# A change to a kernel

A Trainium2 kernel in Tile for eight cores. Each change is traced through the code before it is run; then its result is given, and at the end why.

## The inputs

From the reference program:

~~~python
kernel_name = 'mk_macaron_d1_jaxref_r8_d07b52'
~~~

The reference program's inputs, by name, type and shape, before any split over the cores:

~~~text
L0_attn_x: bfloat16 [4, 1024, 128]
L0_attn_w_qkv: bfloat16 [128, 384]
L0_attn_w_proj: bfloat16 [128, 128]
L0_ffn_router_w: bfloat16 [128, 14]
L0_ffn_rms_w: bfloat16 [14, 128]
L0_ffn_w1: bfloat16 [14, 128, 256]
L0_ffn_w2: bfloat16 [14, 256, 128]
L0_ffn_rms_w_s: bfloat16 [2, 128]
L0_ffn_w1_s: bfloat16 [2, 128, 256]
L0_ffn_w2_s: bfloat16 [2, 256, 128]
~~~

## The kernel

This version passes the check below.

~~~python
import math
import ml_dtypes
import numpy as np
import concourse.bass as bass
from concourse import mybir
from concourse.libnrt import PhysicalAddress, get_dma_mask_from_physical, logical_to_physical_core_id
F32 = mybir.dt.float32
BF16 = mybir.dt.bfloat16
U32 = mybir.dt.uint32
ACT = mybir.ActivationFunctionType
ALU = mybir.AluOpType
AX = mybir.AxisListType
EPS = 1e-5
RMS_EPS = 1.1920929e-07
GATE_EPS = 1e-9
NODE = 128
CHIP = 8
H, DH = 16, 8
SCALE = DH ** -0.5
def input_shard_spec():
    return {"L0_attn_x": (("core_a", "core_b"), None, None)}
def _bf(a):
    return np.asarray(a, np.float32).astype(ml_dtypes.bfloat16)
def _split3(v):
    v = np.asarray(v, np.float64)
    hi = _bf(v).astype(np.float64)
    mid = _bf(v - hi).astype(np.float64)
    lo = _bf(v - hi - mid).astype(np.float64)
    return hi, mid, lo
def _tables():
    slopes = np.array([2.0 ** (-0.5 * (i + 1)) for i in range(H)]) / SCALE
    hi, mid, lo = _split3(slopes)
    kc = np.zeros((2, 128, 8, 2, 64), np.float32)
    qc = np.zeros((2, 128, 512), np.float32)
    mk = np.zeros((2, 128, 64), np.float32)
    sc = np.zeros((128, 8), np.float32)
    u = np.arange(512)
    for par in range(2):
        tok_own = 2 * u + par
        tok_peer = 2 * u + 1 - par
        for r in range(4):
            for s, tok in enumerate((tok_own, tok_peer)):
                t2 = tok.reshape(8, 64)
                for j in range(3):
                    kc[par, 32 * r + 8 + j, :, s, :] = 8 * (t2 // 8)
                    kc[par, 32 * r + 11 + j, :, s, :] = t2 % 8
            for j in range(2):
                qc[par, 32 * r + 14 + j] = 128 * (u // 64) + 64
        w = np.arange(64)
        ktok = np.concatenate([2 * w + par, 2 * w + 1 - par])
        qtok = 2 * w + par
        mk[par] = (ktok[:, None] <= qtok[None, :])
    for g in range(4):
        for r in range(4):
            h = 4 * g + r
            for j in range(2):
                sc[32 * r + 8 + 3 * j, g] = hi[h]
                sc[32 * r + 9 + 3 * j, g] = mid[h]
                sc[32 * r + 10 + 3 * j, g] = lo[h]
                sc[32 * r + 14 + j, 4 + g] = -(hi, mid)[j][h]
    sel = np.zeros((128, 128), np.float32)
    for r in range(4):
        sel[32 * r + 8, 32 * r:32 * r + 32] = 1.0
    return kc.reshape(2, 128, 1024), qc, mk, sc, sel
def kernel(tc, ins, outs):
    nc = tc.nc
    x_in = ins["L0_attn_x"]
    out = outs[0]
    kc_np, qc_np, mk_np, sc_np, sel_np = _tables()
    kc_d = nc.inline_tensor(_bf(kc_np), name="kc_tab")
    qc_d = nc.inline_tensor(_bf(qc_np), name="qc_tab")
    mk_d = nc.inline_tensor(_bf(mk_np), name="mk_tab")
    sc_d = nc.inline_tensor(sc_np, name="sc_tab")
    sel_d = nc.inline_tensor(_bf(sel_np), name="sel_tab")
    idf_d = nc.inline_tensor(np.eye(128, dtype=np.float32), name="idf_tab")
    idb_d = nc.inline_tensor(_bf(np.eye(128)), name="idb_tab")
    misc_np = np.zeros((128, 24), np.float32)
    misc_np[:, 0:14] = np.arange(14)[None, :]
    misc_np[:, 16:18] = -0.5
    misc_np[:, 18:20] = -0.5
    misc_d = nc.inline_tensor(misc_np, name="misc_tab")
    gd = [nc.dram_tensor("gates_dram%d" % s, [14, 256], BF16) for s in range(2)]
    par = nc.sync.partition_id() % 2
    with (
        tc.sbuf_pool(name="const", bufs=1) as cp,
        tc.sbuf_pool(name="big", bufs=1) as bp,
        tc.sbuf_pool(name="work", bufs=2) as wp,
        tc.sbuf_pool(name="abuf", bufs=4) as ap_,
        tc.psum_pool(name="pz", bufs=2) as pz,
        tc.psum_pool(name="pacc", bufs=2) as pacc,
        tc.psum_pool(name="pm", bufs=2) as pm,
    ):
        xt = bp.tile([128, 4, 128], BF16, name="xt")
        xv = x_in[0].rearrange("(t p two) d -> two p t d", two=2, p=128)
        nc.sync.dma_start(xt[:], xv[bass.ds(par, 1)].squeeze(0))
        idf = cp.tile([128, 128], F32, name="idf")
        nc.scalar.dma_start(idf[:], idf_d[:])
        misc = cp.tile([128, 24], F32, name="misc")
        nc.scalar.dma_start(misc[:], misc_d[:])
        rw_b = cp.tile([128, 14], BF16, name="rw_b")
        nc.scalar.dma_start(rw_b[:], ins["L0_ffn_router_w"][:])
        rms_b = cp.tile([16, 128], BF16, name="rms_b")
        nc.sync.dma_start(rms_b[0:2, :], ins["L0_ffn_rms_w_s"][:])
        nc.sync.dma_start(rms_b[2:16, :], ins["L0_ffn_rms_w"][:])
        idb = cp.tile([128, 128], BF16, name="idb")
        nc.sync.dma_start(idb[:], idb_d[:])
        w1 = bp.tile([128, 16, 256], BF16, name="w1")
        w2 = bp.tile([128, 16, 2, 128], BF16, name="w2")
        nc.sync.dma_start(w1[:, 0:2], ins["L0_ffn_w1_s"][:].rearrange("e d f -> d e f"))
        nc.sync.dma_start(w2[:, 0:2], ins["L0_ffn_w2_s"][:].rearrange("e (p c) d -> p e c d", c=2))
        for a, b in ((0, 4), (4, 10), (10, 14)):
            nc.sync.dma_start(w1[:, 2 + a:2 + b], ins["L0_ffn_w1"][a:b].rearrange("e d f -> d e f"))
            nc.sync.dma_start(w2[:, 2 + a:2 + b], ins["L0_ffn_w2"][a:b].rearrange("e (p c) d -> p e c d", c=2))
        wqkv = bp.tile([128, 3, 4, 4, 8], BF16, name="wqkv")
        nc.sync.dma_start(wqkv[:], ins["L0_attn_w_qkv"][:].rearrange("d (t g r k) -> d t g r k", t=3, g=4, r=4))
        wpj = bp.tile([128, 4, 128], BF16, name="wpj")
        nc.gpsimd.memset(wpj[:], 0.0)
        wpv = ins["L0_attn_w_proj"][:].rearrange("(g r k) n -> r k g n", g=4, r=4)
        for r in range(4):
            nc.scalar.dma_start(wpj[32 * r:32 * r + 8], wpv[r])
        kc = bp.tile([128, 2, 512], BF16, name="kc")
        nc.sync.dma_start(kc[:], kc_d[:].rearrange("two p (s n) -> two p s n", s=2)[bass.ds(par, 1)].squeeze(0))
        qc = bp.tile([128, 512], BF16, name="qc")
        nc.sync.dma_start(qc[:], qc_d[:][bass.ds(par, 1)].squeeze(0))
        mk = cp.tile([128, 64], BF16, name="mk")
        nc.sync.dma_start(mk[:], mk_d[:][bass.ds(par, 1)].squeeze(0))
        sc = cp.tile([128, 8], F32, name="sc")
        nc.scalar.dma_start(sc[:], sc_d[:])
        sel = cp.tile([128, 128], BF16, name="sel")
        nc.scalar.dma_start(sel[:], sel_d[:])
        rw32 = cp.tile([128, 14], F32, name="rw32")
        nc.vector.tensor_copy(rw32[:], rw_b[:])
        rmp = pm.tile([128, 16], BF16, name="rmp", tag="m")
        nc.tensor.transpose(rmp[:], rms_b[:], idb[0:16, 0:16])
        rmsT = cp.tile([128, 16], F32, name="rmsT")
        nc.vector.tensor_copy(rmsT[:], rmp[:])
        w1s = bp.tile([128, 16, 256], BF16, name="w1s")
        for e in range(16):
            if e < 4:
                nc.vector.tensor_scalar(w1s[:, e], w1[:, e], rmsT[:, e:e + 1], None, ALU.mult)
            else:
                nc.gpsimd.tensor_scalar(w1s[:, e], w1[:, e], rmsT[:, e:e + 1], None, ALU.mult)
        wqa = bp.tile([128, 2, 4, 4, 32], BF16, name="wqa")
        nc.gpsimd.memset(wqa[:], 0.0)
        for t in range(2):
            nc.gpsimd.tensor_copy(wqa[:, t, :, :, 0:8], wqkv[:, t])
        vaug = bp.tile([128, 8, 16, 32], BF16, name="vaug")
        nc.gpsimd.memset(vaug[:], 1.0)
        hall = bp.tile([128, 2, 4, 2, 64], BF16, name="hall")
        hown = bp.tile([128, 2, 256], BF16, name="hown")
        hpeer = bp.tile([128, 2, 256], BF16, name="hpeer")
        kaug = [bp.tile([128, 2, 512], BF16, name="kaug%d" % g) for g in range(4)]
        qaug = [bp.tile([128, 512], BF16, name="qaug%d" % g) for g in range(4)]
        x1 = bp.tile([128, 4, 128], F32, name="x1")
        x2 = bp.tile([128, 4, 128], F32, name="x2")
        obuf = bp.tile([128, 4, 4, 2, 128], BF16, name="obuf")
        nc.vector.memset(obuf[:], 0.0)
        def ln_stats(src, s):
            mv = wp.tile([128, 2, 2], F32, name="mv")
            for t in range(2):
                st = wp.tile([128, 6], F32, name="st%d" % t)
                nc.vector.bn_stats(st[:], src[:, 2 * s + t])
                nc.vector.bn_aggr(mv[:, t], st[:])
            return mv
        def ffn_norm(src, s):
            mv = ln_stats(src, s)
            ab = wp.tile([128, 2, 2], F32, name="ab")
            nc.vector.tensor_scalar(ab[:, 0], mv[:, :, 1], EPS, None, ALU.add)
            nc.vector.tensor_scalar(ab[:, 1], mv[:, :, 1], 1.0 + RMS_EPS, RMS_EPS * EPS, ALU.mult, ALU.add)
            pw = wp.tile([128, 2, 2], F32, name="pw")
            nc.gpsimd.tensor_tensor(pw[:], ab[:], misc[:, 16:20].rearrange("p (a b) -> p a b", a=2), ALU.pow)
            xs = wp.tile([128, 2, 128], F32, name="xs")
            for t in range(2):
                nc.vector.tensor_scalar(xs[:, t], src[:, 2 * s + t], mv[:, t, 0:1], pw[:, 1, t:t + 1], ALU.subtract, ALU.mult)
            ir = wp.tile([128, 2], F32, name="ir")
            nc.vector.tensor_tensor(ir[:], pw[:, 0], ab[:, 1], ALU.mult)
            nc.vector.tensor_tensor(ir[:], ir[:], pw[:, 1], ALU.mult)
            tp = pm.tile([128, 2, 128], F32, name="tp", tag="m")
            for t in range(2):
                nc.tensor.transpose(tp[:, t], xs[:, t], idf[:])
            h16 = wp.tile([128, 256], BF16, name="h16")
            nc.vector.tensor_copy(h16[:], tp[:])
            h32 = wp.tile([128, 256], F32, name="h32")
            nc.scalar.copy(h32[:], tp[:])
            return h16, h32, ir
        def gates(h32, ir, s):
            lp = pm.tile([128, 2, 14], F32, name="lp", tag="m")
            for t in range(2):
                nc.tensor.matmul(lp[:, t], h32[:, 128 * t:128 * t + 128], rw32[:], start=True, stop=True)
            lg = wp.tile([128, 2, 14], F32, name="lg")
            nc.vector.tensor_tensor(lg[:], lp[:], ir[:].unsqueeze(2).to_broadcast([128, 2, 14]), ALU.mult)
            m8 = wp.tile([128, 2, 8], F32, name="m8")
            i8 = wp.tile([128, 2, 8], U32, name="i8")
            for t in range(2):
                nc.vector.max(m8[:, t], lg[:, t])
                nc.vector.max_index(i8[:, t], m8[:, t], lg[:, t])
            idx = wp.tile([128, 2, 2], F32, name="idx")
            nc.vector.tensor_copy(idx[:], i8[:, :, 0:2])
            ee = wp.tile([128, 2, 2, 14], F32, name="ee")
            d = wp.tile([128, 2, 14], F32, name="d")
            nc.vector.tensor_tensor(d[:], lg[:], m8[:, :, 0:1].to_broadcast([128, 2, 14]), ALU.subtract)
            th = wp.tile([128, 2, 14], F32, name="th")
            nc.scalar.activation(th[:], d[:], ACT.Tanh, scale=0.5)
            nc.vector.tensor_scalar(th[:], th[:], -1.0, 1.0, ALU.mult, ALU.add)
            rc = wp.tile([128, 2, 14], F32, name="rc")
            nc.vector.reciprocal(rc[:], th[:])
            nc.vector.tensor_scalar(ee[:, 0], rc[:], 2.0, -1.0, ALU.mult, ALU.add)
            io = misc[:, 0:14].unsqueeze(1).to_broadcast([128, 2, 14])
            o1 = wp.tile([128, 2, 14], F32, name="o1")
            o2 = wp.tile([128, 2, 14], F32, name="o2")
            nc.vector.tensor_tensor(o1[:], io, idx[:, :, 0:1].to_broadcast([128, 2, 14]), ALU.is_equal)
            nc.vector.tensor_tensor(o2[:], io, idx[:, :, 1:2].to_broadcast([128, 2, 14]), ALU.is_equal)
            nc.vector.tensor_tensor(o1[:], o1[:], o2[:], ALU.add)
            nc.vector.tensor_tensor(ee[:, 1], ee[:, 0], o1[:], ALU.mult)
            sm = wp.tile([128, 2, 2], F32, name="sm")
            nc.vector.tensor_reduce(sm[:], ee[:], AX.X, ALU.add)
            dn = wp.tile([128, 2], F32, name="dn")
            nc.vector.scalar_tensor_tensor(dn[:], sm[:, 0], GATE_EPS, sm[:, 1], ALU.mult, ALU.add)
            nc.vector.reciprocal(dn[:], dn[:])
            gt = wp.tile([128, 2, 14], F32, name="gt")
            nc.vector.tensor_tensor(gt[:], ee[:, 1], dn[:].unsqueeze(2).to_broadcast([128, 2, 14]), ALU.mult)
            gp = pm.tile([14, 2, 128], F32, name="gp", tag="m")
            for t in range(2):
                nc.tensor.transpose(gp[:, t], gt[:, t], idf[:])
            gT = wp.tile([14, 256], BF16, name="gT")
            nc.vector.tensor_copy(gT[:], gp[:])
            nc.sync.dma_start(gd[s][:], gT[:])
            G = wp.tile([128, 14, 256], BF16, name="G")
            nc.sync.dma_start(G[:, 0:6], gd[s][0:6].partition_broadcast(128))
            nc.sync.dma_start(G[:, 6:14], gd[s][6:14].partition_broadcast(128))
            return G
        def ffn(src, s, emit):
            h16, h32, ir = ffn_norm(src, s)
            G = gates(h32, ir, s)
            y = pacc.tile([128, 2, 128], F32, name="y", tag="acc")
            for k in range(8):
                z = pz.tile([128, 2, 2, 256], F32, name="z", tag="z")
                for e in range(2):
                    for c in range(2):
                        nc.tensor.matmul(z[:, e, c], w1s[:, 2 * k + e, c::2], h16[:], start=True, stop=True)
                a = ap_.tile([128, 2, 2, 256], BF16, name="a")
                nc.scalar.activation(a[:], z[:], ACT.Silu)
                if k:
                    a2 = ap_.tile([128, 2, 2, 256], BF16, name="a2")
                    gv = G[:, 2 * k - 2:2 * k].unsqueeze(2).to_broadcast([128, 2, 2, 256])
                    nc.vector.tensor_tensor(a2[:], a[:], gv, ALU.mult)
                    a = a2
                for t in range(2):
                    for e in range(2):
                        for c in range(2):
                            nc.tensor.matmul(
                                y[:, t], a[:, e, c, 128 * t:128 * t + 128], w2[:, 2 * k + e, c],
                                start=(k == 0 and t == 0 and e == 0 and c == 0), stop=(k == 7 and e == 1 and c == 1),
                                skip_group_check=True,
                            )
            emit(y)
        def attn_h(s):
            mv = ln_stats(x1, s)
            va = wp.tile([128, 2], F32, name="va")
            nc.vector.tensor_scalar(va[:], mv[:, :, 1], EPS, None, ALU.add)
            rs = wp.tile([128, 2], F32, name="rs")
            nc.gpsimd.tensor_tensor(rs[:], va[:], misc[:, 16:18], ALU.pow)
            hn = wp.tile([128, 2, 128], BF16, name="hn")
            for t in range(2):
                nc.vector.tensor_scalar(hn[:, t], x1[:, 2 * s + t], mv[:, t, 0:1], rs[:, t:t + 1], ALU.subtract, ALU.mult)
            tp = pm.tile([128, 256], BF16, name="tpb", tag="m")
            for t in range(2):
                nc.tensor.transpose(tp[:, 128 * t:128 * t + 128], hn[:, t], idb[:])
            nc.vector.tensor_copy(hown[:, s], tp[:])
            nc.gpsimd.tensor_copy(hall[:, s, :, 0], hown[:, s].rearrange("p (a n) -> p a n", a=4))
        def phys(logical):
            return logical_to_physical_core_id(logical, 0, trn_type="TRN2")
        def engines(src, dst, n, skip=0):
            free = get_dma_mask_from_physical(src, dst)
            got = [e for e in range(16) if free >> e & 1][skip:skip + n]
            assert len(got) == n, (src, dst, free)
            return sum(1 << e for e in got)
        def send_peer(cc, s):
            for arm in tc.SwitchCoreId([mybir.EngineType.Pool], n=NODE):
                me = arm.pa.phys
                base = arm.logical - arm.logical % CHIP
                peer = phys(base + ((arm.logical % CHIP) ^ 1))
                pa = PhysicalAddress.from_phys(peer)
                cc.remote_dma(
                    hpeer[:, s], hown[:, s], remote_sem=cc.sems[s], pid=pa.pnc, routing_id=pa.rid,
                    dma_engine_mask=engines(me, peer, 8),
                )
            cc.wait_inc(cc.sems[s], 8, acquire=[hpeer[:, s]])
        def send_root(cc, s, fin):
            for arm in tc.SwitchCoreId([mybir.EngineType.Pool], n=NODE):
                me = arm.pa.phys
                rank = arm.logical % CHIP
                root = phys(arm.logical - rank)
                pa = PhysicalAddress.from_phys(root)
                for t in range(2):
                    cc.remote_dma(
                        obuf[:, 2 * s + t, rank // 2, rank % 2], fin[:, t], remote_sem=cc.sems[2 + s], pid=pa.pnc, routing_id=pa.rid,
                        dma_engine_mask=engines(me, root, 4, 4 * t),
                    )
                if rank == 0:
                    cc.wait_inc(cc.sems[2 + s], 64, acquire=[obuf[:, 2 * s:2 * s + 2]])
        def qkv(s):
            nc.vector.tensor_copy(hall[:, s, :, 1], hpeer[:, s].rearrange("p (a n) -> p a n", a=4))
            for g in range(4):
                qp = pm.tile([128, 256], F32, name="qp", tag="m")
                nc.tensor.matmul(qp[:], wqa[:, 0, g].rearrange("d r k -> d (r k)"), hown[:, s], start=True, stop=True)
                nc.vector.scalar_tensor_tensor(qaug[g][:, 256 * s:256 * s + 256], qp[:], sc[:, g:g + 1], qc[:, 256 * s:256 * s + 256], ALU.add, ALU.add)
                kp = pm.tile([128, 512], F32, name="kp", tag="m")
                nc.tensor.matmul(kp[:], wqa[:, 1, g].rearrange("d r k -> d (r k)"), hall[:, s].rearrange("d a b n -> d (a b n)"), start=True, stop=True)
                nc.vector.scalar_tensor_tensor(kaug[g][:, s], kp[:], sc[:, 4 + g:5 + g], kc[:, s], ALU.add, ALU.add)
            vp = pm.tile([128, 4, 128], F32, name="vp", tag="m")
            for b in range(4):
                nc.tensor.matmul(vp[:, b], hall[:, s, b].rearrange("d a n -> d (a n)"), wqkv[:, 2].rearrange("d g r k -> d (g r k)"), start=True, stop=True)
            for b in range(4):
                nc.vector.tensor_copy(vaug[:, 4 * s + b, :, 0:8], vp[:, b].rearrange("p (h k) -> p h k", k=8))
        UNITS = (
            [[(0, 0, 256), (1, 64, 192), (3, 192, 64)], [(2, 128, 128)]],
            [[(0, 0, 256), (1, 0, 256)], [(2, 0, 256), (3, 0, 256)], [(4, 0, 256), (5, 64, 192), (7, 192, 64)], [(6, 128, 128)]],
        )
        def attn(s):
            oT = []
            for g in range(4):
                acc = pacc.tile([128, 256], F32, name="acc", tag="acc")
                nparts = sum(len(u) for u in UNITS[s])
                for rp in range(2):
                    cnt = 0
                    for unit in UNITS[s]:
                        S = pz.tile([128, 2, 512], F32, name="S", tag="z")
                        n = sum(w for _, _, w in unit)
                        for rr in range(2):
                            r = 2 * rp + rr
                            o = 0
                            for kb, q0, w in unit:
                                ks = kaug[g][32 * r:32 * r + 16, kb // 4, 128 * (kb % 4):128 * (kb % 4) + 128]
                                nc.tensor.matmul(
                                    S[:, rr, o:o + w], ks, qaug[g][32 * r:32 * r + 16, 256 * s + q0:256 * s + q0 + w],
                                    start=True, stop=True, tile_position=(32 * r, 0),
                                )
                                o += w
                        P = ap_.tile([128, 2, 512], BF16, name="P")
                        nc.scalar.activation(P[:, :, 0:n], S[:, :, 0:n], ACT.Exp, scale=SCALE)
                        o = 0
                        for kb, q0, w in unit:
                            if 256 * s + q0 == 64 * kb:
                                mb = mk[:].unsqueeze(1).to_broadcast([128, 2, 64])
                                nc.vector.tensor_tensor(P[:, :, o:o + 64], P[:, :, o:o + 64], mb, ALU.mult)
                            o += w
                        o = 0
                        for kb, q0, w in unit:
                            for rr in range(2):
                                r = 2 * rp + rr
                                nc.tensor.matmul(
                                    acc[32 * r:32 * r + 32, q0:q0 + w], vaug[:, kb, 4 * g + r], P[:, rr, o:o + w],
                                    start=(cnt == 0), stop=(cnt == nparts - 1), tile_position=(0, 32 * r), skip_group_check=True,
                                )
                            cnt += 1
                            o += w
                ab = wp.tile([128, 256], BF16, name="accs")
                nc.vector.tensor_copy(ab[:], acc[:])
                R = pm.tile([128, 256], F32, name="R", tag="m")
                nc.tensor.matmul(R[:], sel[:], ab[:], start=True, stop=True)
                rec = wp.tile([128, 256], F32, name="rec")
                nc.vector.reciprocal(rec[:], R[:])
                o_ = wp.tile([128, 256], BF16, name="oT%d" % g)
                nc.vector.tensor_tensor(o_[:], ab[:], rec[:], ALU.mult)
                oT.append(o_)
            for t in range(2):
                pp = pm.tile([128, 128], F32, name="pp", tag="m")
                for g in range(4):
                    nc.tensor.matmul(pp[:], oT[g][:, 128 * t:128 * t + 128], wpj[:, g], start=(g == 0), stop=(g == 3))
                nc.vector.tensor_tensor(x2[:, 2 * s + t], pp[:], x1[:, 2 * s + t], ALU.add)
        with tc.collective(
            replica_groups=[list(range(8))], shared_outs=[hpeer[:], obuf[:]], sems=4,
        ) as cc:
            for s in range(2):
                def emit1(y, s=s):
                    nc.vector.scalar_tensor_tensor(x1[:, 2 * s:2 * s + 2], y[:], 0.5, xt[:, 2 * s:2 * s + 2], ALU.mult, ALU.add)
                ffn(xt, s, emit1)
                attn_h(s)
                send_peer(cc, s)
            for s in range(2):
                qkv(s)
                attn(s)
            for s in range(2):
                fin = wp.tile([128, 2, 128], BF16, name="fin")
                def emit2(y, s=s, fin=fin):
                    nc.vector.scalar_tensor_tensor(fin[:], y[:], 0.5, x2[:, 2 * s:2 * s + 2], ALU.mult, ALU.add)
                ffn(x2, s, emit2)
                send_root(cc, s, fin)
        ov = out[:].rearrange("b (t p q) d -> p t b (q d)", t=4, q=2)
        for t in range(4):
            nc.sync.dma_start(ov[:, t], obuf[:, t].rearrange("p b q d -> p b (q d)"))
~~~

## The check

Each version is built for the chip and then run in the instruction-level simulator with its race detector on. The run must end, and the outputs must be finite and agree with the reference within bounds. A version can fail by a data race, a semaphore race, a deadlock, NaN or inf, wrong values, a read of memory that it has not written, or a refusal by the build. The simulator fills memory that was never written with NaN and refuses most reads of bytes that still belong to an earlier tile. Tile gives a tile its slot at its first write; tiles of one tag take their slots in the order in which the code first writes them, while other ready work may be reordered; a deadlock over slots is found when the kernel is built.

## Change 1, to the kernel above

~~~diff
--- before.py
+++ after.py
@@ -58,34 +58,31 @@
                 sc[32 * r + 9 + 3 * j, g] = mid[h]
                 sc[32 * r + 10 + 3 * j, g] = lo[h]
                 sc[32 * r + 14 + j, 4 + g] = -(hi, mid)[j][h]
-    sel = np.zeros((128, 128), np.float32)
-    for r in range(4):
-        sel[32 * r + 8, 32 * r:32 * r + 32] = 1.0
-    return kc.reshape(2, 128, 1024), qc, mk, sc, sel
+    return kc.reshape(2, 128, 1024), qc, mk, sc
 def kernel(tc, ins, outs):
     nc = tc.nc
     x_in = ins["L0_attn_x"]
     out = outs[0]
-    kc_np, qc_np, mk_np, sc_np, sel_np = _tables()
+    kc_np, qc_np, mk_np, sc_np = _tables()
     kc_d = nc.inline_tensor(_bf(kc_np), name="kc_tab")
     qc_d = nc.inline_tensor(_bf(qc_np), name="qc_tab")
     mk_d = nc.inline_tensor(_bf(mk_np), name="mk_tab")
     sc_d = nc.inline_tensor(sc_np, name="sc_tab")
-    sel_d = nc.inline_tensor(_bf(sel_np), name="sel_tab")
     idf_d = nc.inline_tensor(np.eye(128, dtype=np.float32), name="idf_tab")
     idb_d = nc.inline_tensor(_bf(np.eye(128)), name="idb_tab")
     misc_np = np.zeros((128, 24), np.float32)
     misc_np[:, 0:14] = np.arange(14)[None, :]
-    misc_np[:, 16:18] = -0.5
-    misc_np[:, 18:20] = -0.5
+    misc_np[:, 16:20] = -0.5
     misc_d = nc.inline_tensor(misc_np, name="misc_tab")
-    gd = [nc.dram_tensor("gates_dram%d" % s, [14, 256], BF16) for s in range(2)]
+    gd = [nc.dram_tensor("gates_dram%d" % s, [14, 256], BF16) for s in range(4)]
     par = nc.sync.partition_id() % 2
     with (
         tc.sbuf_pool(name="const", bufs=1) as cp,
         tc.sbuf_pool(name="big", bufs=1) as bp,
         tc.sbuf_pool(name="work", bufs=2) as wp,
-        tc.sbuf_pool(name="abuf", bufs=4) as ap_,
+        tc.sbuf_pool(name="abuf", bufs=12) as ap_,
+        tc.sbuf_pool(name="gbuf", bufs=4) as gp_,
+        tc.sbuf_pool(name="pbuf", bufs=6) as pp_,
         tc.psum_pool(name="pz", bufs=2) as pz,
         tc.psum_pool(name="pacc", bufs=2) as pacc,
         tc.psum_pool(name="pm", bufs=2) as pm,
@@ -93,31 +90,30 @@
         xt = bp.tile([128, 4, 128], BF16, name="xt")
         xv = x_in[0].rearrange("(t p two) d -> two p t d", two=2, p=128)
         nc.sync.dma_start(xt[:], xv[bass.ds(par, 1)].squeeze(0))
+        rms_b = cp.tile([16, 128], BF16, name="rms_b")
+        nc.scalar.dma_start(rms_b[0:2, :], ins["L0_ffn_rms_w_s"][:])
+        nc.scalar.dma_start(rms_b[2:16, :], ins["L0_ffn_rms_w"][:])
+        idb = cp.tile([128, 128], BF16, name="idb")
+        nc.scalar.dma_start(idb[:], idb_d[:])
+        w1 = bp.tile([128, 16, 256], BF16, name="w1")
+        w2 = bp.tile([128, 16, 2, 128], BF16, name="w2")
+        nc.scalar.dma_start(w1[:, 0:2], ins["L0_ffn_w1_s"][:].rearrange("e d f -> d e f"))
+        misc = cp.tile([128, 24], F32, name="misc")
+        nc.scalar.dma_start(misc[:], misc_d[:])
         idf = cp.tile([128, 128], F32, name="idf")
         nc.scalar.dma_start(idf[:], idf_d[:])
-        misc = cp.tile([128, 24], F32, name="misc")
-        nc.scalar.dma_start(misc[:], misc_d[:])
+        nc.sync.dma_start(w1[:, 2:6], ins["L0_ffn_w1"][0:4].rearrange("e d f -> d e f"))
         rw_b = cp.tile([128, 14], BF16, name="rw_b")
         nc.scalar.dma_start(rw_b[:], ins["L0_ffn_router_w"][:])
-        rms_b = cp.tile([16, 128], BF16, name="rms_b")
-        nc.sync.dma_start(rms_b[0:2, :], ins["L0_ffn_rms_w_s"][:])
-        nc.sync.dma_start(rms_b[2:16, :], ins["L0_ffn_rms_w"][:])
-        idb = cp.tile([128, 128], BF16, name="idb")
-        nc.sync.dma_start(idb[:], idb_d[:])
-        w1 = bp.tile([128, 16, 256], BF16, name="w1")
-        w2 = bp.tile([128, 16, 2, 128], BF16, name="w2")
-        nc.sync.dma_start(w1[:, 0:2], ins["L0_ffn_w1_s"][:].rearrange("e d f -> d e f"))
-        nc.sync.dma_start(w2[:, 0:2], ins["L0_ffn_w2_s"][:].rearrange("e (p c) d -> p e c d", c=2))
+        nc.scalar.dma_start(w2[:, 0:2], ins["L0_ffn_w2_s"][:].rearrange("e (p c) d -> p e c d", c=2))
+        for a, b in ((4, 10), (10, 14)):
+            nc.sync.dma_start(w1[:, 2 + a:2 + b], ins["L0_ffn_w1"][a:b].rearrange("e d f -> d e f"))
         for a, b in ((0, 4), (4, 10), (10, 14)):
-            nc.sync.dma_start(w1[:, 2 + a:2 + b], ins["L0_ffn_w1"][a:b].rearrange("e d f -> d e f"))
             nc.sync.dma_start(w2[:, 2 + a:2 + b], ins["L0_ffn_w2"][a:b].rearrange("e (p c) d -> p e c d", c=2))
         wqkv = bp.tile([128, 3, 4, 4, 8], BF16, name="wqkv")
         nc.sync.dma_start(wqkv[:], ins["L0_attn_w_qkv"][:].rearrange("d (t g r k) -> d t g r k", t=3, g=4, r=4))
-        wpj = bp.tile([128, 4, 128], BF16, name="wpj")
-        nc.gpsimd.memset(wpj[:], 0.0)
-        wpv = ins["L0_attn_w_proj"][:].rearrange("(g r k) n -> r k g n", g=4, r=4)
-        for r in range(4):
-            nc.scalar.dma_start(wpj[32 * r:32 * r + 8], wpv[r])
+        wpj = bp.tile([128, 128], BF16, name="wpj")
+        nc.sync.dma_start(wpj[:], ins["L0_attn_w_proj"][:])
         kc = bp.tile([128, 2, 512], BF16, name="kc")
         nc.sync.dma_start(kc[:], kc_d[:].rearrange("two p (s n) -> two p s n", s=2)[bass.ds(par, 1)].squeeze(0))
         qc = bp.tile([128, 512], BF16, name="qc")
@@ -125,28 +121,15 @@
         mk = cp.tile([128, 64], BF16, name="mk")
         nc.sync.dma_start(mk[:], mk_d[:][bass.ds(par, 1)].squeeze(0))
         sc = cp.tile([128, 8], F32, name="sc")
-        nc.scalar.dma_start(sc[:], sc_d[:])
-        sel = cp.tile([128, 128], BF16, name="sel")
-        nc.scalar.dma_start(sel[:], sel_d[:])
+        nc.sync.dma_start(sc[:], sc_d[:])
         rw32 = cp.tile([128, 14], F32, name="rw32")
-        nc.vector.tensor_copy(rw32[:], rw_b[:])
+        rmsT = cp.tile([128, 16], F32, name="rmsT")
         rmp = pm.tile([128, 16], BF16, name="rmp", tag="m")
         nc.tensor.transpose(rmp[:], rms_b[:], idb[0:16, 0:16])
-        rmsT = cp.tile([128, 16], F32, name="rmsT")
         nc.vector.tensor_copy(rmsT[:], rmp[:])
         w1s = bp.tile([128, 16, 256], BF16, name="w1s")
-        for e in range(16):
-            if e < 4:
-                nc.vector.tensor_scalar(w1s[:, e], w1[:, e], rmsT[:, e:e + 1], None, ALU.mult)
-            else:
-                nc.gpsimd.tensor_scalar(w1s[:, e], w1[:, e], rmsT[:, e:e + 1], None, ALU.mult)
         wqa = bp.tile([128, 2, 4, 4, 32], BF16, name="wqa")
-        nc.gpsimd.memset(wqa[:], 0.0)
-        for t in range(2):
-            nc.gpsimd.tensor_copy(wqa[:, t, :, :, 0:8], wqkv[:, t])
         vaug = bp.tile([128, 8, 16, 32], BF16, name="vaug")
-        nc.gpsimd.memset(vaug[:], 1.0)
-        hall = bp.tile([128, 2, 4, 2, 64], BF16, name="hall")
         hown = bp.tile([128, 2, 256], BF16, name="hown")
         hpeer = bp.tile([128, 2, 256], BF16, name="hpeer")
         kaug = [bp.tile([128, 2, 512], BF16, name="kaug%d" % g) for g in range(4)]
@@ -154,7 +137,13 @@
         x1 = bp.tile([128, 4, 128], F32, name="x1")
         x2 = bp.tile([128, 4, 128], F32, name="x2")
         obuf = bp.tile([128, 4, 4, 2, 128], BF16, name="obuf")
-        nc.vector.memset(obuf[:], 0.0)
+        neg = misc[:, 16:20].rearrange("p (a b) -> p a b", a=2)
+        def prep_w1(e):
+            eng = nc.scalar if e < 4 else (nc.gpsimd if e >= 9 else nc.vector)
+            if e < 4:
+                nc.scalar.activation(w1s[:, e], w1[:, e], ACT.Copy, scale=rmsT[:, e:e + 1])
+            else:
+                eng.tensor_scalar(w1s[:, e], w1[:, e], rmsT[:, e:e + 1], None, ALU.mult)
         def ln_stats(src, s):
             mv = wp.tile([128, 2, 2], F32, name="mv")
             for t in range(2):
@@ -165,25 +154,24 @@
         def ffn_norm(src, s):
             mv = ln_stats(src, s)
             ab = wp.tile([128, 2, 2], F32, name="ab")
+            nc.vector.tensor_scalar(ab[:, 1], mv[:, :, 1], 1.0 + RMS_EPS, RMS_EPS * EPS, ALU.mult, ALU.add)
             nc.vector.tensor_scalar(ab[:, 0], mv[:, :, 1], EPS, None, ALU.add)
-            nc.vector.tensor_scalar(ab[:, 1], mv[:, :, 1], 1.0 + RMS_EPS, RMS_EPS * EPS, ALU.mult, ALU.add)
             pw = wp.tile([128, 2, 2], F32, name="pw")
-            nc.gpsimd.tensor_tensor(pw[:], ab[:], misc[:, 16:20].rearrange("p (a b) -> p a b", a=2), ALU.pow)
+            nc.gpsimd.tensor_tensor(pw[:], ab[:], neg, ALU.pow)
             xs = wp.tile([128, 2, 128], F32, name="xs")
+            tp = pm.tile([128, 2, 128], F32, name="tp", tag="m")
             for t in range(2):
                 nc.vector.tensor_scalar(xs[:, t], src[:, 2 * s + t], mv[:, t, 0:1], pw[:, 1, t:t + 1], ALU.subtract, ALU.mult)
-            ir = wp.tile([128, 2], F32, name="ir")
-            nc.vector.tensor_tensor(ir[:], pw[:, 0], ab[:, 1], ALU.mult)
-            nc.vector.tensor_tensor(ir[:], ir[:], pw[:, 1], ALU.mult)
-            tp = pm.tile([128, 2, 128], F32, name="tp", tag="m")
-            for t in range(2):
                 nc.tensor.transpose(tp[:, t], xs[:, t], idf[:])
             h16 = wp.tile([128, 256], BF16, name="h16")
             nc.vector.tensor_copy(h16[:], tp[:])
             h32 = wp.tile([128, 256], F32, name="h32")
-            nc.scalar.copy(h32[:], tp[:])
+            nc.vector.tensor_copy(h32[:], tp[:])
+            ir = wp.tile([128, 2], F32, name="ir")
+            nc.vector.tensor_tensor(ir[:], pw[:, 0], ab[:, 1], ALU.mult)
+            nc.vector.tensor_tensor(ir[:], ir[:], pw[:, 1], ALU.mult)
             return h16, h32, ir
-        def gates(h32, ir, s):
+        def gates(h32, ir, dram):
             lp = pm.tile([128, 2, 14], F32, name="lp", tag="m")
             for t in range(2):
                 nc.tensor.matmul(lp[:, t], h32[:, 128 * t:128 * t + 128], rw32[:], start=True, stop=True)
@@ -193,24 +181,25 @@
             i8 = wp.tile([128, 2, 8], U32, name="i8")
             for t in range(2):
                 nc.vector.max(m8[:, t], lg[:, t])
-                nc.vector.max_index(i8[:, t], m8[:, t], lg[:, t])
-            idx = wp.tile([128, 2, 2], F32, name="idx")
-            nc.vector.tensor_copy(idx[:], i8[:, :, 0:2])
             ee = wp.tile([128, 2, 2, 14], F32, name="ee")
             d = wp.tile([128, 2, 14], F32, name="d")
             nc.vector.tensor_tensor(d[:], lg[:], m8[:, :, 0:1].to_broadcast([128, 2, 14]), ALU.subtract)
             th = wp.tile([128, 2, 14], F32, name="th")
             nc.scalar.activation(th[:], d[:], ACT.Tanh, scale=0.5)
-            nc.vector.tensor_scalar(th[:], th[:], -1.0, 1.0, ALU.mult, ALU.add)
-            rc = wp.tile([128, 2, 14], F32, name="rc")
-            nc.vector.reciprocal(rc[:], th[:])
-            nc.vector.tensor_scalar(ee[:, 0], rc[:], 2.0, -1.0, ALU.mult, ALU.add)
+            for t in range(2):
+                nc.vector.max_index(i8[:, t], m8[:, t], lg[:, t])
+            idx = wp.tile([128, 2, 2], F32, name="idx")
+            nc.vector.tensor_copy(idx[:], i8[:, :, 0:2])
             io = misc[:, 0:14].unsqueeze(1).to_broadcast([128, 2, 14])
             o1 = wp.tile([128, 2, 14], F32, name="o1")
             o2 = wp.tile([128, 2, 14], F32, name="o2")
             nc.vector.tensor_tensor(o1[:], io, idx[:, :, 0:1].to_broadcast([128, 2, 14]), ALU.is_equal)
             nc.vector.tensor_tensor(o2[:], io, idx[:, :, 1:2].to_broadcast([128, 2, 14]), ALU.is_equal)
             nc.vector.tensor_tensor(o1[:], o1[:], o2[:], ALU.add)
+            nc.vector.tensor_scalar(th[:], th[:], -1.0, 1.0, ALU.mult, ALU.add)
+            rc = wp.tile([128, 2, 14], F32, name="rc")
+            nc.vector.reciprocal(rc[:], th[:])
+            nc.vector.tensor_scalar(ee[:, 0], rc[:], 2.0, -1.0, ALU.mult, ALU.add)
             nc.vector.tensor_tensor(ee[:, 1], ee[:, 0], o1[:], ALU.mult)
             sm = wp.tile([128, 2, 2], F32, name="sm")
             nc.vector.tensor_reduce(sm[:], ee[:], AX.X, ALU.add)
@@ -224,36 +213,33 @@
                 nc.tensor.transpose(gp[:, t], gt[:, t], idf[:])
             gT = wp.tile([14, 256], BF16, name="gT")
             nc.vector.tensor_copy(gT[:], gp[:])
-            nc.sync.dma_start(gd[s][:], gT[:])
+            nc.sync.dma_start(dram[:], gT[:])
             G = wp.tile([128, 14, 256], BF16, name="G")
-            nc.sync.dma_start(G[:, 0:6], gd[s][0:6].partition_broadcast(128))
-            nc.sync.dma_start(G[:, 6:14], gd[s][6:14].partition_broadcast(128))
+            nc.sync.dma_start(G[:, 0:6], dram[0:6].partition_broadcast(128))
+            nc.sync.dma_start(G[:, 6:14], dram[6:14].partition_broadcast(128))
             return G
-        def ffn(src, s, emit):
-            h16, h32, ir = ffn_norm(src, s)
-            G = gates(h32, ir, s)
-            y = pacc.tile([128, 2, 128], F32, name="y", tag="acc")
-            for k in range(8):
-                z = pz.tile([128, 2, 2, 256], F32, name="z", tag="z")
+        def new_y():
+            return pacc.tile([128, 2, 128], F32, name="y", tag="acc")
+        def unit(k, h16, G, y):
+            z = pz.tile([128, 2, 2, 256], F32, name="z", tag="z")
+            for e in range(2):
+                for c in range(2):
+                    nc.tensor.matmul(z[:, e, c], w1s[:, 2 * k + e, c::2], h16[:], start=True, stop=True)
+            a = ap_.tile([128, 2, 2, 256], BF16, name="a")
+            nc.scalar.activation(a[:], z[:], ACT.Silu)
+            if k:
+                a2 = gp_.tile([128, 2, 2, 256], BF16, name="a2")
+                gv = G[:, 2 * k - 2:2 * k].unsqueeze(2).to_broadcast([128, 2, 2, 256])
+                nc.vector.tensor_tensor(a2[:], a[:], gv, ALU.mult)
+                a = a2
+            for t in range(2):
                 for e in range(2):
                     for c in range(2):
-                        nc.tensor.matmul(z[:, e, c], w1s[:, 2 * k + e, c::2], h16[:], start=True, stop=True)
-                a = ap_.tile([128, 2, 2, 256], BF16, name="a")
-                nc.scalar.activation(a[:], z[:], ACT.Silu)
-                if k:
-                    a2 = ap_.tile([128, 2, 2, 256], BF16, name="a2")
-                    gv = G[:, 2 * k - 2:2 * k].unsqueeze(2).to_broadcast([128, 2, 2, 256])
-                    nc.vector.tensor_tensor(a2[:], a[:], gv, ALU.mult)
-                    a = a2
-                for t in range(2):
-                    for e in range(2):
-                        for c in range(2):
-                            nc.tensor.matmul(
-                                y[:, t], a[:, e, c, 128 * t:128 * t + 128], w2[:, 2 * k + e, c],
-                                start=(k == 0 and t == 0 and e == 0 and c == 0), stop=(k == 7 and e == 1 and c == 1),
-                                skip_group_check=True,
-                            )
-            emit(y)
+                        nc.tensor.matmul(
+                            y[:, t], a[:, e, c, 128 * t:128 * t + 128], w2[:, 2 * k + e, c],
+                            start=(k == 0 and t == 0 and e == 0 and c == 0), stop=(k == 7 and e == 1 and c == 1),
+                            skip_group_check=True,
+                        )
         def attn_h(s):
             mv = ln_stats(x1, s)
             va = wp.tile([128, 2], F32, name="va")
@@ -261,13 +247,11 @@
             rs = wp.tile([128, 2], F32, name="rs")
             nc.gpsimd.tensor_tensor(rs[:], va[:], misc[:, 16:18], ALU.pow)
             hn = wp.tile([128, 2, 128], BF16, name="hn")
+            tp = pm.tile([128, 256], BF16, name="tpb", tag="m")
             for t in range(2):
                 nc.vector.tensor_scalar(hn[:, t], x1[:, 2 * s + t], mv[:, t, 0:1], rs[:, t:t + 1], ALU.subtract, ALU.mult)
-            tp = pm.tile([128, 256], BF16, name="tpb", tag="m")
-            for t in range(2):
                 nc.tensor.transpose(tp[:, 128 * t:128 * t + 128], hn[:, t], idb[:])
             nc.vector.tensor_copy(hown[:, s], tp[:])
-            nc.gpsimd.tensor_copy(hall[:, s, :, 0], hown[:, s].rearrange("p (a n) -> p a n", a=4))
         def phys(logical):
             return logical_to_physical_core_id(logical, 0, trn_type="TRN2")
         def engines(src, dst, n, skip=0):
@@ -300,93 +284,135 @@
                 if rank == 0:
                     cc.wait_inc(cc.sems[2 + s], 64, acquire=[obuf[:, 2 * s:2 * s + 2]])
         def qkv(s):
-            nc.vector.tensor_copy(hall[:, s, :, 1], hpeer[:, s].rearrange("p (a n) -> p a n", a=4))
+            ho = hown[:, s].rearrange("p (a n) -> p a n", a=4)
+            hp = hpeer[:, s].rearrange("p (a n) -> p a n", a=4)
             for g in range(4):
+                kp = pm.tile([128, 4, 2, 64], F32, name="kp", tag="m")
+                wk = wqa[:, 1, g].rearrange("d r k -> d (r k)")
+                nc.tensor.matmul(kp[:, :, 0], wk, ho, start=True, stop=True)
+                nc.tensor.matmul(kp[:, :, 1], wk, hp, start=True, stop=True)
+                nc.vector.scalar_tensor_tensor(kaug[g][:, s], kp[:].rearrange("p a b n -> p (a b n)"), sc[:, 4 + g:5 + g], kc[:, s], ALU.add, ALU.add)
                 qp = pm.tile([128, 256], F32, name="qp", tag="m")
                 nc.tensor.matmul(qp[:], wqa[:, 0, g].rearrange("d r k -> d (r k)"), hown[:, s], start=True, stop=True)
                 nc.vector.scalar_tensor_tensor(qaug[g][:, 256 * s:256 * s + 256], qp[:], sc[:, g:g + 1], qc[:, 256 * s:256 * s + 256], ALU.add, ALU.add)
-                kp = pm.tile([128, 512], F32, name="kp", tag="m")
-                nc.tensor.matmul(kp[:], wqa[:, 1, g].rearrange("d r k -> d (r k)"), hall[:, s].rearrange("d a b n -> d (a b n)"), start=True, stop=True)
-                nc.vector.scalar_tensor_tensor(kaug[g][:, s], kp[:], sc[:, 4 + g:5 + g], kc[:, s], ALU.add, ALU.add)
-            vp = pm.tile([128, 4, 128], F32, name="vp", tag="m")
-            for b in range(4):
-                nc.tensor.matmul(vp[:, b], hall[:, s, b].rearrange("d a n -> d (a n)"), wqkv[:, 2].rearrange("d g r k -> d (g r k)"), start=True, stop=True)
-            for b in range(4):
-                nc.vector.tensor_copy(vaug[:, 4 * s + b, :, 0:8], vp[:, b].rearrange("p (h k) -> p h k", k=8))
-        UNITS = (
-            [[(0, 0, 256), (1, 64, 192), (3, 192, 64)], [(2, 128, 128)]],
-            [[(0, 0, 256), (1, 0, 256)], [(2, 0, 256), (3, 0, 256)], [(4, 0, 256), (5, 64, 192), (7, 192, 64)], [(6, 128, 128)]],
-        )
-        def attn(s):
-            oT = []
-            for g in range(4):
-                acc = pacc.tile([128, 256], F32, name="acc", tag="acc")
-                nparts = sum(len(u) for u in UNITS[s])
-                for rp in range(2):
-                    cnt = 0
-                    for unit in UNITS[s]:
-                        S = pz.tile([128, 2, 512], F32, name="S", tag="z")
-                        n = sum(w for _, _, w in unit)
-                        for rr in range(2):
-                            r = 2 * rp + rr
-                            o = 0
-                            for kb, q0, w in unit:
-                                ks = kaug[g][32 * r:32 * r + 16, kb // 4, 128 * (kb % 4):128 * (kb % 4) + 128]
-                                nc.tensor.matmul(
-                                    S[:, rr, o:o + w], ks, qaug[g][32 * r:32 * r + 16, 256 * s + q0:256 * s + q0 + w],
-                                    start=True, stop=True, tile_position=(32 * r, 0),
-                                )
-                                o += w
-                        P = ap_.tile([128, 2, 512], BF16, name="P")
-                        nc.scalar.activation(P[:, :, 0:n], S[:, :, 0:n], ACT.Exp, scale=SCALE)
-                        o = 0
-                        for kb, q0, w in unit:
-                            if 256 * s + q0 == 64 * kb:
-                                mb = mk[:].unsqueeze(1).to_broadcast([128, 2, 64])
-                                nc.vector.tensor_tensor(P[:, :, o:o + 64], P[:, :, o:o + 64], mb, ALU.mult)
-                            o += w
-                        o = 0
-                        for kb, q0, w in unit:
-                            for rr in range(2):
-                                r = 2 * rp + rr
-                                nc.tensor.matmul(
-                                    acc[32 * r:32 * r + 32, q0:q0 + w], vaug[:, kb, 4 * g + r], P[:, rr, o:o + w],
-                                    start=(cnt == 0), stop=(cnt == nparts - 1), tile_position=(0, 32 * r), skip_group_check=True,
-                                )
-                            cnt += 1
-                            o += w
-                ab = wp.tile([128, 256], BF16, name="accs")
-                nc.vector.tensor_copy(ab[:], acc[:])
-                R = pm.tile([128, 256], F32, name="R", tag="m")
-                nc.tensor.matmul(R[:], sel[:], ab[:], start=True, stop=True)
-                rec = wp.tile([128, 256], F32, name="rec")
-                nc.vector.reciprocal(rec[:], R[:])
-                o_ = wp.tile([128, 256], BF16, name="oT%d" % g)
-                nc.vector.tensor_tensor(o_[:], ab[:], rec[:], ALU.mult)
-                oT.append(o_)
-            for t in range(2):
+                if g == 0:
+                    wv = wqkv[:, 2].rearrange("d g r k -> d (g r k)")
+                    vp = pm.tile([128, 4, 16, 8], F32, name="vp", tag="m")
+                    for b in range(4):
+                        for i, hx in enumerate((ho, hp)):
+                            nc.tensor.matmul(vp[64 * i:64 * i + 64, b].rearrange("p h k -> p (h k)"), hx[:, b], wv, start=True, stop=True, tile_position=(0, 64 * i))
+                    nc.vector.tensor_copy(vaug[:, 4 * s:4 * s + 4, :, 0:8].rearrange("p b h k -> p (b h) k"), vp[:].rearrange("p b h k -> p (b h) k"))
+        def s_units(s):
+            b = 4 * s
+            units = []
+            for rp in range(2):
+                hd = (2 * rp, 2 * rp + 1)
+                if s:
+                    units.append((hd, 512, [(0, 0, 256, 0), (1, 0, 256, 256)], False))
+                    units.append((hd, 512, [(2, 0, 256, 0), (3, 0, 256, 256)], False))
+                units.append((hd, 512, [
+                    (b, 0, 256, 192), (b + 3, 192, 64, 0), (b + 2, 128, 64, 64), (b + 1, 64, 64, 128), (b + 2, 192, 64, 448)], True))
+            units.append(((0, 1, 2, 3), 128, [(b + 1, 128, 128, 0)], False))
+            return units
+        def attn_g(s, g):
+            acc = pacc.tile([128, 256], F32, name="acc", tag="acc")
+            units = s_units(s)
+            seen = set()
+            for ui, (hd, wid, pieces, masked) in enumerate(units):
+                nh = len(hd)
+                S = pz.tile([128, nh, wid], F32, name="S", tag="z")
+                for kb, q0, w, o in pieces:
+                    for i, r in enumerate(hd):
+                        ks = kaug[g][32 * r:32 * r + 16, kb // 4, 128 * (kb % 4):128 * (kb % 4) + 128]
+                        nc.tensor.matmul(
+                            S[:, i, o:o + w], ks, qaug[g][32 * r:32 * r + 16, 256 * s + q0:256 * s + q0 + w],
+                            start=True, stop=True, tile_position=(32 * r, 0),
+                        )
+                P = pp_.tile([128, nh, wid], BF16, name="P%d" % nh)
+                nc.scalar.activation(P[:], S[:], ACT.Exp, scale=SCALE)
+                if masked:
+                    for i in range(nh):
+                        v = P[:, i, 0:256].rearrange("p (a n) -> p a n", a=4)
+                        nc.vector.tensor_tensor(v, v, mk[:].unsqueeze(1).to_broadcast([128, 4, 64]), ALU.mult)
+                for pi, (kb, q0, w, o) in enumerate(pieces):
+                    for i, r in enumerate(hd):
+                        nc.tensor.matmul(
+                            acc[32 * r:32 * r + 32, q0:q0 + w], vaug[:, kb, 4 * g + r], P[:, i, o:o + w],
+                            start=r not in seen, stop=(ui == len(units) - 1),
+                            tile_position=(0, 32 * r), skip_group_check=True,
+                        )
+                        seen.add(r)
+            ab = wp.tile([128, 256], BF16, name="accs%d" % g)
+            nc.vector.tensor_copy(ab[:], acc[:])
+            return ab
+        def attn_out(s, abs_):
+            for t in range(2):
+                tp = pm.tile([128, 16, 32], BF16, name="otp", tag="m")
+                for g in range(4):
+                    nc.tensor.transpose(tp[:, 4 * g:4 * g + 4].rearrange("p r k -> p (r k)"), abs_[g][:, 128 * t:128 * t + 128], idb[:])
+                rec = wp.tile([128, 16, 1], F32, name="rec")
+                nc.vector.reciprocal(rec[:], tp[:, :, 8:9])
+                o_ = wp.tile([128, 16, 8], BF16, name="o_")
+                nc.vector.tensor_tensor(o_[:], tp[:, :, 0:8], rec[:].to_broadcast([128, 16, 8]), ALU.mult)
+                tq = pm.tile([128, 128], BF16, name="tq", tag="m")
+                nc.tensor.transpose(tq[:], o_[:].rearrange("p h k -> p (h k)"), idb[:])
+                oT = wp.tile([128, 128], BF16, name="oT")
+                nc.vector.tensor_copy(oT[:], tq[:])
                 pp = pm.tile([128, 128], F32, name="pp", tag="m")
-                for g in range(4):
-                    nc.tensor.matmul(pp[:], oT[g][:, 128 * t:128 * t + 128], wpj[:, g], start=(g == 0), stop=(g == 3))
+                nc.tensor.matmul(pp[:], oT[:], wpj[:], start=True, stop=True)
                 nc.vector.tensor_tensor(x2[:, 2 * s + t], pp[:], x1[:, 2 * s + t], ALU.add)
+        ov = out[:].rearrange("b (t p q) d -> p t b (q d)", t=4, q=2)
         with tc.collective(
             replica_groups=[list(range(8))], shared_outs=[hpeer[:], obuf[:]], sems=4,
         ) as cc:
+            for e in range(4):
+                prep_w1(e)
+            pre = [ffn_norm(xt, 0)]
+            nc.vector.tensor_copy(rw32[:], rw_b[:])
+            pre.append(ffn_norm(xt, 1))
+            G = [gates(pre[0][1], pre[0][2], gd[0])]
+            for e in range(4, 16):
+                prep_w1(e)
+            nc.gpsimd.memset(wqa[:], 0.0)
+            for t in range(2):
+                nc.gpsimd.tensor_copy(wqa[:, t, :, :, 0:8], wqkv[:, t])
+            nc.gpsimd.memset(vaug[:], 1.0)
+            nc.gpsimd.memset(obuf[:], 0.0)
+            G.append(gates(pre[1][1], pre[1][2], gd[1]))
             for s in range(2):
-                def emit1(y, s=s):
-                    nc.vector.scalar_tensor_tensor(x1[:, 2 * s:2 * s + 2], y[:], 0.5, xt[:, 2 * s:2 * s + 2], ALU.mult, ALU.add)
-                ffn(xt, s, emit1)
-                attn_h(s)
-                send_peer(cc, s)
+                y = new_y()
+                for k in range(8):
+                    unit(k, pre[s][0], G[s], y)
+                nc.vector.scalar_tensor_tensor(x1[:, 2 * s:2 * s + 2], y[:], 0.5, xt[:, 2 * s:2 * s + 2], ALU.mult, ALU.add)
+                if s == 0:
+                    attn_h(0)
+            send_peer(cc, 0)
+            attn_h(1)
+            qkv(0)
+            send_peer(cc, 1)
+            with tc.manual_schedule(engines={mybir.EngineType.Activation}):
+                abs_ = [attn_g(0, g) for g in range(4)]
+                attn_out(0, abs_)
+                qkv(1)
+                abs_ = [attn_g(1, 0), attn_g(1, 1)]
+                p0 = ffn_norm(x2, 0)
+                abs_.append(attn_g(1, 2))
+                g0 = gates(p0[1], p0[2], gd[2])
+                abs_.append(attn_g(1, 3))
+                attn_out(1, abs_)
+                y = new_y()
+                for k in range(8):
+                    if k == 6:
+                        p1 = ffn_norm(x2, 1)
+                    unit(k, p0[0], g0, y)
+                fin = [wp.tile([128, 2, 128], BF16, name="fin") for _ in range(2)]
+                nc.vector.scalar_tensor_tensor(fin[0][:], y[:], 0.5, x2[:, 0:2], ALU.mult, ALU.add)
+                g1 = gates(p1[1], p1[2], gd[3])
+                y = new_y()
+                for k in range(8):
+                    unit(k, p1[0], g1, y)
+                nc.vector.scalar_tensor_tensor(fin[1][:], y[:], 0.5, x2[:, 2:4], ALU.mult, ALU.add)
             for s in range(2):
-                qkv(s)
-                attn(s)
-            for s in range(2):
-                fin = wp.tile([128, 2, 128], BF16, name="fin")
-                def emit2(y, s=s, fin=fin):
-                    nc.vector.scalar_tensor_tensor(fin[:], y[:], 0.5, x2[:, 2 * s:2 * s + 2], ALU.mult, ALU.add)
-                ffn(x2, s, emit2)
-                send_root(cc, s, fin)
-        ov = out[:].rearrange("b (t p q) d -> p t b (q d)", t=4, q=2)
-        for t in range(4):
-            nc.sync.dma_start(ov[:, t], obuf[:, t].rearrange("p b q d -> p b (q d)"))
+                send_root(cc, s, fin[s])
+                for t in range(2 * s, 2 * s + 2):
+                    nc.sync.dma_start(ov[:, t], obuf[:, t].rearrange("p b q d -> p b (q d)"))
~~~

### Trace

1. Hunks in order.
 - Tables and pools: `sel` goes. `gd` grows to 4. `abuf` goes to 12, and `gbuf` 4 and `pbuf` 6 are new.
 - Loads: queues and order change. `wpj` becomes `[128, 128]`.
 - Setup: `hall` goes. `w1s`, `wqa`, `vaug` and `obuf` are filled inside the collective, with `obuf` on gpsimd.
 - `ffn_norm`, `gates`: reordered, `dram` passed in. `ffn` is split into `new_y` and `unit`.
 - `qkv`: reads `hpeer` directly and writes `vp` in two column tiles.
 - `attn`: becomes `s_units`, `attn_g`, `attn_out`, with a new four-head S tile.
 - Main body: phases interleave under `manual_schedule`, and output DMAs move inside the collective.

2. Space. PSUM: `z` slots are 4 KiB, two banks, times 2 = 4 banks; `acc` 2; `m` 2; total 8, as before. SBUF: `a` 12×2 = 24 KiB, `a2` 8, P2 12, P4 6, G 14, and the large constants about 60 KiB. The sum is far below 208 KiB.

3. Held tiles. Do `pre` and `G` lists exceed `bufs=2`? `h16` has two live tiles (`pre[0]`, `pre[1]`); `p0` takes the first slot after s=0 units and `p1` the second. `G` follows the same pattern: g0 reuses G[0], g1 reuses G[1]. Both `fin` tiles fit in two slots. `y` and `acc` share two slots and are first written in code order, each evacuated before the third is required. No cycle appears.

4. First writers of moved data. `rmsT` is written from `rmp` before `prep_w1`. `rw32` is copied before `gates`. `wqa` is zeroed and filled before `qkv(0)`; `vaug` is set to 1.0 before columns 0:8 are overwritten. Each is a Tile dependency within the core.

5. `qkv`. `kp[:, :, 0]` and `kp[:, :, 1]` write alternate 64-column blocks; the second `start=True` clears bits, not data, so the first half survives. The flattened order (a, own/peer, n) equals the former `hall` order. `vp[64 * i:64 * i + 64, b]` gives own keys on partitions 0-63 and peer keys on 64-127, matching `ktok`. These are column tiles in different quadrants, which may share a bank. `hpeer[:, 0]` is read after `cc.wait_inc(cc.sems[0], 8, ...)`.

6. Piece coverage, s=0, b=0. Columns written in the masked unit: 192-447 (kb 0, q 0-255), 0-63 (kb 3, q 192), 64-127 (kb 2, q 128), 128-191 (kb 1, q 64), 448-511 (kb 2, q 192). All 512 are written, so Exp reads no unwritten PSUM. Columns 0-255 are exactly the four diagonal blocks. The last unit adds kb 1, q 128-255. For s=1, kb 0..3 take all 256 queries first. Causal coverage is complete.

7. `acc` flags. The first piece for each r covers 256 columns with `start=r not in seen`, and its bits are per quadrant, so head r clears only quadrant r. Later pieces accumulate. This is correct.

8. `attn_out`. `tp[:, 4g+r, k]` holds head h on lanes of tokens; column 8 holds the denominator from the ones in `vaug`. `o_` flattens to 8h+k, which is the row order of `L0_attn_w_proj`. Vector takes one PSUM operand per instruction. Values match.

9. S banks. With nh=2, wid=512, `S[:, i]` occupies 2 KiB, so each head and its row tile has its own bank. With nh=4, wid=128, `S` is 4×128×4 = 2048 bytes, a single bank. The four matmuls have `tile_position=(32 * r, 0)` for r = 0, 1, 2, 3, K=16, and write all 128 partitions at columns 0, 128, 256, 384 of that bank. Does anything separate them? They are consecutive on TensorE, with no wait, and different row groups run concurrently, starting about 4 ns apart. The Trainium skill's PSUM page says different row tiles may not access one bank at the same time, that software must keep them apart, and that such writes into one bank × quadrant raise a collision. Disjoint columns do not help. Tile gives TensorE pairs queue order only, and the tiling exception is precisely row tiles. No printed line closes this. It occurs at the last unit of every `attn_g` call.

10. `obuf`. Formerly `nc.vector.memset(obuf[:], 0.0)` stood before `tc.collective`. Now `nc.gpsimd.memset(obuf[:], 0.0)` stands after entry, while `shared_outs` lists `obuf[:]`. Core 2 writes `obuf[:, 2*s+t, 1, 0]` on core 0 in `send_root`. Does core 2 wait for anything core 0 does after its memset? `sems[0]` and `sems[1]` come from core 3, its peer (`(arm.logical % CHIP) ^ 1`), and core 3's come from core 2. Only core 1 exchanges with core 0. So cores 2 to 7 have no printed order after core 0's memset, other than whatever readiness the collective signals. If that is signalled at entry, the memset and the remote write are unordered. The code of `tc.collective` is not printed, so where readiness is raised stays open; this is a second possible race, in the same class.

11. Remaining places. Semaphores: peers add 8 once on `sems[s]`; root gets 8 cores × 2 DMAs × 4 engines = 64, matching `wait_inc`. The s=0 output DMAs read `obuf[:, 0:2]` after that wait, and s=1 writes go to `obuf[:, 2:4]`, which are disjoint. Under the Activation order, `gates` for g0 puts its Tanh after group 2's Exp and needs only `p0`, already produced from x2 of s=0; no loop forms. `activation(..., ACT.Copy, scale=rmsT[...])` takes a per-partition pointer, which is legal.

12. Weighing. Arithmetic, space, slots and semaphore counts hold. The four-head S tile puts four concurrent row tiles in one bank on every attention group, with no wait; that is met first. The moved `obuf` memset is a further cross-core hazard dependent on unseen entry code. Both point to an unordered-access failure. The remaining doubt is whether the check models row-tile concurrency and when readiness is signalled. The forecast is a data race.

Verdict before the run: it fails with a data race (chance of passing: 30 in 100).

### Result

The version failed with a data race.

~~~text
concourse.bass_interp.WorkerRaceCondition: Worker process crashed during simulation: 1 (exit code 1), 2 (exit code 1), 3 (exit code 1), 4 (exit code 1), 7 (exit code 1), 8 (exit code 1)
Worker 1 raised bass_rust.PsumBankConflict: PSUM bank conflict (core 0): PE WRITE(S_1001) and the earlier PE WRITE(S_1001) both use PSUM bank 0, partitions 0-31, and nothing orders them: the earlier instruction is PE instruction #488 and engine PE is only synchronized with PE instructions through #480. PSUM collision: two Tensor Engine matmuls from different row tiles (stationary operands at SBUF partitions 0 and 32, tiling mode 32x128) write the same PSUM bank quadrant (partitions 0-127 and 0-127) without ordering. The PE array runs different row tiles of one tiling mode concurrently; on trn2 [cut]
Prior Instruction I-1002 :  PE Matmult wait:S[Activation_88]>=23 out=[dt.float32@S_1001_set:[[512, 128], [1, 128]]] in=[dt.bfloat16@qaug0_172_set+128:[[512, 16], [1, 128]], dt.bfloat16@kaug0_168_set+128:[[1024, 16], [1, 128]]] start_tensor_calc=True stop_tensor_calc=True tile_size=(32, 128) tile_position=(0, 0) ldweights=False  layer=timed_kernel
Current Instruction I-1003 :  PE Matmult out=[dt.float32@S_1001_set+128:[[512, 128], [1, 128]]] in=[dt.bfloat16@qaug0_172_set+16512:[[512, 16], [1, 128]], dt.bfloat16@kaug0_168_set+32896:[[1024, 16], [1, 128]]] start_tensor_calc=True stop_tensor_calc=True tile_size=(32, 128) tile_position=(32, 0) ldweights=False  layer=timed_kernel
Prior Instruction Traceback:
File "kernel.py", line 394, in kernel
abs_ = [attn_g(0, g) for g in range(4)]
File "kernel.py", line 327, in attn_g
nc.tensor.matmul(
~~~

## Trying a fix

Step 9 found this fault. I-1002 at `tile_position=(0, 0)` and I-1003 at `(32, 0)` both write S_1001, bank 0, at columns 0 and 128. Each head of a pair needs its own bank, which two-head tail units with 512-column rows supply within the existing `z` slots.

~~~diff
--- before.py
+++ after.py
@@ -313,5 +313,6 @@
                 units.append((hd, 512, [
                     (b, 0, 256, 192), (b + 3, 192, 64, 0), (b + 2, 128, 64, 64), (b + 1, 64, 64, 128), (b + 2, 192, 64, 448)], True))
-            units.append(((0, 1, 2, 3), 128, [(b + 1, 128, 128, 0)], False))
+            for hd in ((0, 1), (2, 3)):
+                units.append((hd, 128, [(b + 1, 128, 128, 0)], False))
             return units
         def attn_g(s, g):
@@ -321,5 +322,5 @@
             for ui, (hd, wid, pieces, masked) in enumerate(units):
                 nh = len(hd)
-                S = pz.tile([128, nh, wid], F32, name="S", tag="z")
+                S = pz.tile([128, nh, 512], F32, name="S", tag="z")
                 for kb, q0, w, o in pieces:
                     for i, r in enumerate(hd):
@@ -329,6 +330,6 @@
                             start=True, stop=True, tile_position=(32 * r, 0),
                         )
-                P = pp_.tile([128, nh, wid], BF16, name="P%d" % nh)
-                nc.scalar.activation(P[:], S[:], ACT.Exp, scale=SCALE)
+                P = pp_.tile([128, nh, 512], BF16, name="P%d" % nh)
+                nc.scalar.activation(P[:, :, 0:wid], S[:, :, 0:wid], ACT.Exp, scale=SCALE)
                 if masked:
                     for i in range(nh):
@@ -339,5 +340,5 @@
                         nc.tensor.matmul(
                             acc[32 * r:32 * r + 32, q0:q0 + w], vaug[:, kb, 4 * g + r], P[:, i, o:o + w],
-                            start=r not in seen, stop=(ui == len(units) - 1),
+                            start=r not in seen, stop=(ui >= len(units) - 2),
                             tile_position=(0, 32 * r), skip_group_check=True,
                         )
~~~

Every S tile now holds two heads, each in its own 2 KiB bank, and a slot's reuse waits for Exp. The `z` tag stays at four banks and `P4` disappears. Exp reads only written columns, and each head gets one stopping matmul. The tail adds one S tile per group without a slot cycle. The remaining doubt is step 10: `obuf` is zeroed after entry, so a cross-core race may have been hidden. Chance of passing: 66 in 100.

The patched version failed with a data race.

~~~text
concourse.bass_interp.WorkerRaceCondition: Worker process crashed during simulation: 1 (exit code 1)
Worker 1 raised bass_rust.RaceCondition: Multi-core race on obuf_178: prior op issued by core 0, current op issued by core 3 (detected on core 0)
WRITE(obuf_178) without proper synchronization with prior op WRITE(obuf_178) which is core 0 Pool instruction #19, but this WRITE is only synchronized with core 0 Pool instructions through #4.
Prior Instruction I-297 :  PL Memset wait:S[DMAHOSTGEN0_88]>=16 out=[dt.bfloat16@obuf_178_set:[[4096, 128], [1, 4096]]] mode=Const constant=0  update:S[Pool_88]++1 layer=timed_kernel
[cut]
~~~

### A second try, on top of the first

The PSUM conflict is gone; the race that it hid, suspected in step 10, now shows. Core 0's Pool instruction #19, I-297, is the Memset of `obuf`. Core 3's write to core 0's `obuf` is synchronized only with Pool instructions through #4. In `send_root`, core 3 has rank 3 and writes `obuf[:, 2 * s + t, 1, 1]` there. Its peer exchange is with core 2, so neither of `sems[0]` and `sems[1]` orders it after core 0's memset. Change 1 moved that memset from before `tc.collective` to after entry; the signal behind #4 is likely the collective's readiness, but the message is cut. The repair here finishes the zeroing before that readiness. The old place and Vector line supply this, as in the passing kernel. `hpeer`, the other shared output, has no local write.

~~~diff
--- before.py
+++ after.py
@@ -138,4 +138,5 @@
         x2 = bp.tile([128, 4, 128], F32, name="x2")
         obuf = bp.tile([128, 4, 4, 2, 128], BF16, name="obuf")
+        nc.vector.memset(obuf[:], 0.0)
         neg = misc[:, 16:20].rearrange("p (a b) -> p a b", a=2)
         def prep_w1(e):
@@ -379,5 +380,4 @@
                 nc.gpsimd.tensor_copy(wqa[:, t, :, :, 0:8], wqkv[:, t])
             nc.gpsimd.memset(vaug[:], 1.0)
-            nc.gpsimd.memset(obuf[:], 0.0)
             G.append(gates(pre[1][1], pre[1][2], gd[1]))
             for s in range(2):
~~~

The memset again precedes the collective that shares `obuf`, so every sender's write should follow it, as it did in the passing version. Space, slots and counts do not change: 64 increments still complete each root wait, and the other cores still read zeros. The output DMAs inside the collective read row pairs that the other `s` does not write. The remaining risk is a later fault that this race hid, in sends or values. Chance of passing: 85 in 100.

The patched version passed the check.

The run confirms the two cures together; the bank hunk alone had only removed the PSUM conflict. The patched version was not run on a chip. Both faults are cured without surplus order. It gives up the four-head tail tile, adding one S tile and one Exp per `attn_g` call, and the `obuf` memset inside the collective. That the signal behind #4 is readiness was a guess at left-out lines, as the try said.

## Why change 1 failed

The Trainium skill's PSUM page gives the first rule: different row tiles must not write one bank × quadrant concurrently. Queue order does not separate them. Before the change `S = pz.tile([128, 2, 512], ...)` gave each `rr`, hence each row tile, its own 2 KiB bank. A chip would be harmed: that page records error 1004 at four or more fp32 columns per matmul, and these write 128.

The second rule: a buffer that other cores write must have its local initialisation ordered before their writes. The `obuf` memset had that order while it stood before `tc.collective`. Inside, nothing held the senders of cores 2 to 7 back until core 0 had zeroed the buffer, and the wait on `cc.sems[2 + s]` orders only core 0's later accesses. Zeros that land late would erase delivered rows.

The trace in hindsight. Steps 9 and 10 decided it, one for each fault. Step 9's bank size, row tiles, columns and missing wait recount correctly. The column tiles of `vp` and `acc` (steps 5 and 7) lie in different quadrants. Step 6's coverage and step 11's count of 64 also hold.

Step 10 left the moved memset open because the body of `tc.collective` is not printed. The second run, with the bank fault removed and the memset still inside, settles it as a race. Step 12's doubt whether the check models row-tile concurrency is settled: it does.

To carry over. When a change packs more heads into one PSUM tile, compute the bytes per head and check that matmuls of one tiling mode from different row tiles (`tile_position=(32 * r, 0)`) never write the same 2 KiB bank and quadrant without a wait or an explicit drain; disjoint columns and TensorE queue order do not protect them. When a change moves the initialisation of a shared output into the collective, ask what makes each remote writer wait for it.
